# A change to a kernel

A Trainium2 kernel in raw Bass for eight cores. Each change is traced through the code before it is run; then its result is given, and at the end why.

## The inputs

From the reference program:

~~~python
kernel_name = 'mk_vit_tower_postln_d1_tok_img768_r4_0d0924'
~~~

The reference program's inputs, by name, type and shape, before any split over the cores:

~~~text
x: float32 [64, 3, 96, 96]
L0_tok_w: float32 [192, 3, 16, 16]
L0_tok_b: float32 [192]
L0_attn_ln_w: float32 [192]
L0_attn_ln_b: float32 [192]
L0_attn_mf_in_w: float32 [768, 192]
L0_attn_mf_conv_w: float32 [384, 4]
L0_attn_mf_conv_b: float32 [384]
L0_attn_mf_xproj_w: float32 [44, 384]
L0_attn_mf_dt_w: float32 [384, 12]
L0_attn_mf_dt_b: float32 [384]
L0_attn_mf_A_log: float32 [384, 16]
L0_attn_mf_D: float32 [384]
L0_attn_mf_out_w: float32 [192, 384]
L0_attn_mb_in_w: float32 [768, 192]
L0_attn_mb_conv_w: float32 [384, 4]
L0_attn_mb_conv_b: float32 [384]
L0_attn_mb_xproj_w: float32 [44, 384]
L0_attn_mb_dt_w: float32 [384, 12]
L0_attn_mb_dt_b: float32 [384]
L0_attn_mb_A_log: float32 [384, 16]
L0_attn_mb_D: float32 [384]
L0_attn_mb_out_w: float32 [192, 384]
L0_attn_proj_w: float32 [192, 384]
L0_attn_proj_b: float32 [192]
L0_ffn_phi: float32 [192, 64, 1]
L0_ffn_scale: float32 [1]
L0_ffn_w1: float32 [64, 192, 768]
L0_ffn_b1: float32 [64, 768]
L0_ffn_w2: float32 [64, 768, 192]
L0_ffn_b2: float32 [64, 192]
~~~

## The kernel

This version passes the check below. Parts that the changes do not touch are left out, as marked.

~~~python
import concourse.bass as bass
from concourse import mybir
from contextlib import ExitStack
F32, BF16 = mybir.dt.float32, mybir.dt.bfloat16
ALU = mybir.AluOpType
ACT = mybir.ActivationFunctionType
AX = mybir.AxisListType
CORES = 8
ALL_IMAGES, COLORS, SIDE, PATCH = 64, 3, 96, 16
GRID = SIDE // PATCH
M = GRID * GRID
IMAGES = ALL_IMAGES // CORES
T = IMAGES * M
PIXELS = COLORS * PATCH * PATCH
KC = PIXELS // 128
PIECES = 5
PIECE = (CORES - 1) * T // (PIECES - 1)
REST_RING = 3
HALVES = 2
D = 192
DH = D // 2
DI = 2 * D
# ... lines 23 to 29 stand in the diff
XD = SPLIT + DR
BLK = 2 * M
NBLK = T // BLK
EXPERTS, HID = 64, 768
HC = HID // 128
PAIRS = EXPERTS // 2
FOURS = EXPERTS // 4
W1_COLS = 3 * HID
W2_COLS = 2 * HC * D
PAIR_COLS = W1_COLS + W2_COLS
EARLY, MIDDLE, LATE = 7, 1, 3
SLOTS = EARLY + MIDDLE + LATE
# ... lines 42 to 47 left out
BANK = 512
# ... lines 49 to 51 left out
class Tally:
    def __init__(self, sem):
        self.sem, self.n = sem, 0
    def add(self, instruction):
        instruction.then_inc(self.sem, 1)
        self.n += 1
        return self.n
    def settle(self, engine, instruction):
        engine.wait_ge(self.sem, self.add(instruction))
def allocate(nc, stack, buffers, shapes, dtype=F32):
    for name, shape in shapes.items():
        buffers[name] = stack.enter_context(nc.sbuf_tensor(name, shape, dtype))[:]
def semaphores(nc, stack, names):
    return [stack.enter_context(nc.semaphore(name)) for name in names.split()]
def bank(mem, k, cols=BANK, rows=128, off=0):
    return mem.psum[0:rows, k * BANK + off:k * BANK + off + cols]
def two_banks(mem, k, cols, rows=128):
    return mem.psum[0:rows, k * BANK:(k + 2) * BANK].rearrange("p (a t) -> p a t", a=2)[:, :, 0:cols]
def parts(packed, layout):
    out, at = {}, 0
# ... lines 72 to 75 left out
def row_stats(nc, mem, ve, rows_of, made=None, first=1):
    for i in range(NBLK):
        if made and i % 2 == 0:
            ve.wait_ge(made, first + i // 2)
        last = nc.vector.bn_stats(mem.stats[:, i, :], rows_of(i))
    return last
def layernorm_scale(nc, mem, ve, chain, var_ready):
    for i in range(NBLK):
        last = nc.vector.bn_aggr(mem.moments[:, i, :], mem.stats[:, i, :])
    chain.settle(ve, last)
    nc.vector.tensor_scalar(mem.rstd, mem.moments[:, :, 1], 1e-5, None, ALU.add).then_inc(var_ready, 1)
# ... lines 87 to 96 left out
def hold_clock(nc, mem, k, count):
    for _ in range(count):
        nc.tensor.transpose(bank(mem, k, 128), mem.ident, mem.ident)
def load_w1(engine, mem, w, pair, loaded):
    slot = pair % W1_SLOTS
    engine.dma_start(mem.w1_slots[slot], w["experts"][pair][:, 0:W1_COLS]).then_inc(loaded.w1[slot], 16)
def load_w2(engine, mem, w, pair, loaded):
    slot = pair % SLOTS
    engine.dma_start(mem.w2_slots[slot], w["experts"][pair][:, W1_COLS:]).then_inc(loaded.w2[slot], 16)
# ... lines 106 to 108 left out
def patch_stage(nc, mem, w, loaded):
    with ExitStack() as stack:
# ... lines 111 to 127 left out
        def chunk_cols(p, half=None):
            step = KC // HALVES
            return slice(0, KC * tokens(p)) if half is None else slice(half * step * tokens(p), (half + 1) * step * tokens(p))
        def high(p, half=None):
            return upper_halves(mem.x[p][:, chunk_cols(p, half)])
        def rest(p, half=None):
            return mem.x_rest[p % REST_RING][:, chunk_cols(p, half)]
        def middle(p, half=None):
            return upper_halves(rest(p, half))
        def low(p, half=None):
# ... lines 138 to 143 left out
        with nc.Block() as block:
            @block.sync
            def _(sp):
# ... lines 147 to 156 left out
            def _(pool):
# ... lines 158 to 171 left out
            def _(act):
# ... lines 173 to 193 left out
                for half in range(2):
                    act.wait_ge(cols_made, half + 1)
                    nc.scalar.activation(mem.hT[:, half, :], bank(mem, 2 + half, T, DH), ACT.Identity,
                                         bias=mem.ln_b[:, half:half + 1], scale=mem.ln_w[:, half:half + 1]).then_inc(cols_kept, 1)
                act.wait_ge(cols_kept, 2)
            @block.vector
            def _(ve):
                chain = Tally(chain_sem)
                def split(p):
                    ve.wait_ge(x_loaded[p], 16)
                    if p >= REST_RING:
                        ve.wait_ge(acc_made, p - REST_RING + 1)
                    for half in range(HALVES):
                        raw = mem.x[p][:, chunk_cols(p, half)]
                        nc.vector.tensor_tensor(rest(p, half), raw, high(p, half), ALU.subtract).then_inc(rest_made, 1)
                    for half in range(HALVES):
                        ve.wait_ge(rest_made, HALVES * p + half + 1)
                        nc.vector.tensor_tensor(low(p, half), rest(p, half), middle(p, half), ALU.subtract).then_inc(low_made, 1)
# ... lines 212 to 231 left out
                for half in range(2):
                    raw, peak, scale, inverse = mem.tok_raw[:, half], *(x[:, half:half + 1] for x in (mem.wq_max, mem.wq_scale, mem.wq_inv))
# ... lines 234 to 279 left out
            def _(pe):
# ... lines 281 to 302 left out
                nc.tensor.matmul(bank(mem, 4, NARROW, BLK, WIDE), mem.wq_scale[0:NARROW, 1:2].broadcast_to([NARROW, BLK]),
                                 mem.ident[0:NARROW, 0:NARROW], start=False, stop=True, skip_group_check=True).then_inc(ws_made, 1)
# ... lines 305 to 323 left out
                for p in range(PIECES):
# ... lines 325 to 329 left out
                    for kind, of in enumerate((high, middle, low)):
                        if kind == 1:
                            pe.wait_ge(rest_made, HALVES * (p + 1))
# ... lines 333 to 342 left out
                nc.tensor.transpose(bank(mem, 6, 128, 1), mem.one_max, mem.ident).then_inc(spread, 1)
# ... lines 344 to 355 left out
                for half in range(2):
                    for i in range(NBLK):
                        last = nc.tensor.transpose(bank(mem, 2 + half, BLK, DH, i * BLK), mem.hn[:, i, half * DH:(half + 1) * DH],
                                                   mem.ident[0:BLK, 0:BLK])
# ... lines 360 to 386 stand in the diff
            return tile.rearrange("p (c t) -> p c t", c=CH)
        def images(tile):
# ... lines 389 to 398 stand in the diff
            return mem.psum[:, IN_BANK * BANK:IN_BANK * BANK + W]
        with nc.Block() as block:
            @block.sync
# ... lines 402 to 422 stand in the diff
                            at = (2 * d + part) * 2 * DI + col
                            last = nc.tensor.matmul(out, mem.in_wT[:, at:at + 128], mem.hT[:, part, :], start=part == 0, stop=part == 1)
                    elif kind == "xd":
                        pe.wait_ge(silu_done, (d + 1) * CH)
                        for k in range(CH):
                            at = (d * CH + k) * XD
                            last = nc.tensor.matmul(out[0:XD], mem.xproj_wT[:, at:at + XD], chunk(mem.u[d], k), start=k == 0, stop=k == CH - 1)
                    else:
# ... lines 431 to 437 stand in the diff
                    if u >= 1:
                        pe.wait_ge(in_made, u)
                    nc.tensor.matmul(bank(mem, B_BANK, T), mem.pick[:, n:n + 1].broadcast_to([SPLIT, 128]), mem.split[d],
                                     start=True, stop=True).then_inc(b_made, 1)
                def spread_c(u):
                    d, n = divmod(u, NS)
                    if u >= 1:
                        pe.wait_ge(c_kept, u)
                    nc.tensor.matmul(bank(mem, C_BANK, T), mem.pick[:, NS + n:NS + n + 1].broadcast_to([SPLIT, 128]), mem.split[d],
                                     start=True, stop=True).then_inc(c_made, 1)
                def add_y(u):
                    d, n = divmod(u, NS)
                    if u < UNITS - 1:
                        pe.wait_ge(z_made, u + 1)
# ... lines 452 to 465 stand in the diff
                def out_product(d, c, i):
                    pe.wait_ge(gated, 2 * d + (1 if c == 0 else 2))
                    step = nc.tensor.matmul(out_psum(i), mem.gated[d][:, c * T + i * BLK:c * T + (i + 1) * BLK],
# ... lines 469 to 471 left out
                def first_output(k):
                    if k < NBLK:
                        residual(k)
                    elif k < (1 + CH) * NBLK:
# ... lines 476 to 502 stand in the diff
                for k in range(NS - 3, (1 + CH) * NBLK):
                    first_output(k)
                for i in range(NBLK):
                    out_product(1, 0, i)
                for i in range(NBLK):
                    for c in range(1, CH):
                        step = out_product(1, c, i)
                    if i % 2 == 1:
                        step.then_inc(out_made, 1)
            @block.scalar
            def _(act):
                def start_conv(d, c):
                    act.wait_ge(made, job("u", d, c) + 1)
# ... lines 516 to 562 stand in the diff
                    act.wait_ge(c_made, u + 1)
                    if u >= C_ROWS:
# ... lines 565 to 620 stand in the diff
            def _(ve):
                chain, tap = Tally(ve_chain), Tally(tap_chain)
                def taps(d):
                    tap_at = [0] * CH
                    for c, k in ((0, 1), (0, 2), (1, 1), (0, 3), (1, 2), (2, 1), (1, 3), (2, 2), (2, 3)):
                        if k == 1:
                            ve.wait_ge(conv_started, d * CH + c + 1)
# ... lines 628 to 632 left out
                        step = nc.vector.scalar_tensor_tensor(tile[:, :, now], raw[:, :, then], mem.conv_w[:, at:at + 1],
                                                              tile[:, :, now], ALU.mult, ALU.add)
                        if k < 3:
                            tap_at[c] = tap.add(step)
                        else:
# ... lines 638 to 668 stand in the diff
                        ve.wait_ge((dtu0_ready, dtu1_ready)[d], 1)
                    ve.wait_ge(b_made, u + 1)
                    if u >= 1:
                        ve.wait_ge(scanned, u)
                    row = bank(mem, B_BANK, T).unsqueeze(1).broadcast_to([128, CH, T])
                    nc.vector.tensor_tensor(chunks(in_psum()), chunks(mem.dtu[d]), row, ALU.mult).then_inc(in_made, 1)
                def scan(u):
                    ve.wait_ge(in_made, u + 1)
                    ve.wait_ge(decayed, u + 1)
                    if u >= FLOWS:
                        d, n = divmod(u - FLOWS, NS)
                        if n == NS - 1:
# ... lines 681 to 719 stand in the diff
                ve.wait_ge(scanned, UNITS)
                ve.wait_ge(c_kept, UNITS)
                for c in range(CH):
                    tile = chunk(mem.flow[(UNITS - 1) % FLOWS], c)
                    nc.vector.tensor_tensor(tile, tile, mem.c_row[(UNITS - 1) % C_ROWS], ALU.mult).then_inc(last_z_made, 1)
# ... lines 725 to 734 left out
        last = nc.vector.tensor_copy(mem.xs[:, pairs, 2 * e, e * IMAGES:(e + 1) * IMAGES].rearrange("p n (a i) -> p n a i", i=2), wide[:, e, pairs])
# ... lines 736 to 739 left out
        half = slice(e * 64, (e + 1) * 64)
        last = nc.scalar.activation(mem.xs[half, pairs, 1, e * IMAGES:(e + 1) * IMAGES].rearrange("p n (a i) -> p n a i", i=2),
                                    narrow[half, pairs], ACT.Copy)
    return last
def route_stage(nc, mem, w, loaded):
    with ExitStack() as stack:
        (chain_sem, var_ready, std_ready, normed, xn_ready, xn_turned, xn_kept, l_made, lc_made,
         tok_shift, tok_exp, slot_shift, slot_exp, d_ready, d_turned, d_masked, mask_made, c_ready, xs_made) = semaphores(
# ... lines 748 to 752 left out
        lc_psum = bank(mem, 5, NBLK * EXPERTS, BLK).rearrange("p (a n) -> p a n", a=NBLK)
        d_psum = bank(mem, 6, NBLK * EXPERTS, BLK).rearrange("p (a n) -> p a n", a=NBLK)
        c_psum = bank(mem, C_TURNED_BANK, T, EXPERTS)
# ... lines 756 to 761 stand in the diff
                sp.wait_ge(xs_made, 1)
                load_w2(sp, mem, w, SLOTS - 1, loaded)
            @block.gpsimd
            def _(pool):
# ... lines 766 to 776 left out
            def _(ve):
                chain = Tally(chain_sem)
# ... lines 779 to 782 left out
                for i in range(NBLK):
                    nc.vector.tensor_scalar(mem.xn[:, i, :], sums(mem, i), mem.moments[:, i, 0:1], mem.norm[:, i:i + 1],
                                            ALU.subtract, ALU.mult).then_inc(xn_ready, 1)
# ... lines 786 to 796 left out
                nc.vector.tensor_tensor(eT, lT, over_tokens, ALU.subtract).then_inc(tok_shift, 1)
                ve.wait_ge(lc_made, 1)
                chain.settle(ve, nc.vector.tensor_reduce(mem.slot_stat, lc_psum, AX.X, ALU.max))
                nc.vector.tensor_tensor(lc_psum, lc_psum, over_slots, ALU.subtract).then_inc(slot_shift, 1)
# ... lines 801 to 803 left out
                nc.vector.tensor_tensor(eT, eT, over_tokens, ALU.mult).then_inc(d_ready, 1)
# ... lines 805 to 809 left out
                for i in range(2):
                    nc.vector.tensor_scalar(mem.d_pair[:, :, :, i, :], d_psum.rearrange("p a (n e) -> p a e n", e=2), mem.mask[:, i:i + 1],
                                            None, ALU.mult).then_inc(d_masked, 1)
                nc.vector.tensor_tensor(mem.c_soft, lc_psum, over_slots, ALU.mult).then_inc(c_ready, 1)
# ... lines 814 to 816 left out
            def _(act):
# ... lines 818 to 820 left out
                for half in range(2):
                    act.wait_ge(xn_turned, half + 1)
                    nc.scalar.activation(mem.xnT[:, half, :], turn_psum[half], ACT.Copy).then_inc(xn_kept, 1)
# ... lines 824 to 831 left out
            def _(pe):
# ... lines 833 to 870 left out
def expert_stage(nc, mem, w, out, loaded):
    with ExitStack() as stack:
# ... lines 873 to 877 left out
        with nc.Block() as block:
            @block.sync
            def _(sp):
# ... lines 881 to 902 left out
            def _(pe):
# ... lines 904 to 967 left out
                def bias():
# ... lines 969 to 988 left out
            def _(act):
# ... lines 990 to 994 left out
                def keep_ys(g):
# ... lines 996 to 998 left out
                    nc.scalar.activation(mem.ys, bank(mem, DOWN_BANK, D), ACT.Copy).then_inc(ys_kept, 1)
                lay_narrow(nc, mem, slice(2, PAIRS)).then_inc(narrow_laid, 1)
                nc.scalar.activation(mem.cT, bank(mem, C_TURNED_BANK, T, EXPERTS), ACT.Copy).then_inc(c_kept, 1)
# ... lines 1002 to 1009 left out
            def _(ve):
                chain = Tally(chain_sem)
                lay_wide(nc, mem, slice(2, PAIRS)).then_inc(wide_laid, 1)
                for g in range(FOURS):
# ... lines 1014 to 1020 left out
                    for hh in range(2):
                        for a in range(2):
# ... lines 1023 to 1025 left out
                            nc.vector.tensor_tensor(dst.rearrange("p t (e b) -> p t e b", e=2), src.rearrange("p t (e b) -> p t e b", e=2),
                                                    b1.unsqueeze(3).broadcast_to([128, 3, 2, IMAGES]), ALU.add).then_inc(biased, 1)
# ... lines 1028 to 1030 left out
                    nc.vector.tensor_tensor(mem.share.rearrange("p (b t) -> p b t", t=M), bank(mem, SHARE_BANK, T).rearrange("p (b t) -> p b t", t=M),
                                            mem.owner.unsqueeze(2).broadcast_to([128, IMAGES, M]), ALU.mult).then_inc(share_kept, 1)
# ... lines 1033 to 1035 left out
def build(nc, w, out):
    buffers = {}
    with ExitStack() as stack:
        buffers["psum"] = stack.enter_context(nc.psum_tensor("psum", [128, 8 * BANK], F32))[:]
# ... lines 1040 to 1047 left out
        size = KC * PIECE
        buffers["x_rest"] = [early[:, k * size:(k + 1) * size] for k in range(REST_RING)]
        lows = early[:, REST_RING * size:REST_RING * size + X_COLS // 2].bitcast(BF16)
        buffers["x_low"] = [lows[:, 0:KC * T]] + [lows[:, KC * (T + p * PIECE):KC * (T + (p + 1) * PIECE)] for p in range(PIECES - 1)]
        assert REST_RING * size + X_COLS // 2 <= EARLY * PAIR_COLS - X_COLS
        slots = [early[:, s * PAIR_COLS:(s + 1) * PAIR_COLS] for s in range(EARLY)]
# ... lines 1054 to 1060 stand in the diff
        assert 3 * W >= W1_COLS
        allocate(nc, mixer, buffers, {
# ... lines 1063 to 1069 stand in the diff
                "tok_raw": [128, 2, PIXELS], "packout": [DH, sum(PACKOUT.values())], "ones": [128, 128], "tok_ab": [128, 2],
                "wq_max": [128, 2], "wq_scale": [128, 2], "wq_inv": [128, 2], "f_max": [128, 2, PIECES - 1], "f_min": [128, 2, PIECES - 1],
                "ends": [128, 2, 2], "one_max": [128, 1], "own_peak": [BLK, 1], "top_max": [1, 1], "q_scale": [BLK, 1], "q_inv": [BLK, 1],
                "ws_row": [BLK, D], "b_row": [BLK, D], "h": [BLK, NBLK, D], "hn": [BLK, NBLK, D], "proj_bias": [BLK, D],
                "phi_sq": [DH, 2 * EXPERTS], "phi_n2": [DH, EXPERTS], "phi_scale": [DH, 1]})
# ... lines 1075 to 1090 stand in the diff
        buffers["xnT"] = last[0:DH, cut:cut + 2 * T].rearrange("p (h t) -> p h t", h=2)
        buffers["eT"] = last[0:EXPERTS, cut + 2 * T:cut + 3 * T]
        assert cut + 3 * T <= W2_COLS
        rows = buffers["rows"][0:BLK]
# ... lines 1095 to 1102 stand in the diff
            "ys": [128, D], "share": [128, T]})
        at = 0
        for name, cols in (("up_out", HID // 2), ("biased", HC * 32), ("hidden", HC * 32)):
# ... lines 1106 to 1108 left out
        mem = type("Memory", (), buffers)
        loaded = type("Loaded", (), {part: semaphores(nc, stack, " ".join(f"loaded_{part}_{s}" for s in range(W1_SLOTS)))
# ... lines 1111 to 1123 left out
    def both(name, p, turn=False):
# ... lines 1125 to 1165 left out
~~~

## The check

Each version is built for the chip and then run in the instruction-level simulator with its race detector on. The run must end, and the outputs must be finite and agree with the reference within bounds. A version can fail by a data race, a semaphore race, a deadlock, NaN or inf, wrong values, a read of memory that it has not written, or a refusal by the build. The simulator fills memory that was never written with NaN and refuses most reads of bytes that still belong to an earlier tile.

## Change 1, to the kernel above

~~~diff
--- before.py
+++ after.py
@@ -23,7 +23,7 @@
 CH = DI // 128
 W = CH * T
 HALF = W // 2
-C_ROWS, FLOWS = 3, 3
+C_ROWS, DECAYS, FLOWS = 3, 3, 4
 NS, DR = 16, 12
 BC = 2 * NS
 SPLIT = 3 * BC
@@ -360,27 +360,30 @@
                     last.then_inc(cols_made, 1)
                 hold_clock(nc, mem, 7, 4)
 Y_BANK, B_BANK, C_BANK, IN_BANK = (0, 6), 2, 3, 4
-SKIP_UNITS = (8, 10, 12, 14)
-PRELUDE = ([("u", d, c) for d in range(2) for c in range(CH)] + [("z", 0, 0), ("z", 0, 1), ("xd", 0, 0), ("z", 0, 2)]
-           + [("dt", 0, c) for c in range(CH)] + [("z", 1, 0), ("xd", 1, 0), ("z", 1, 1), ("z", 1, 2)]
-           + [("dt", 1, c) for c in range(CH)])
-READERS = {("u", 0): "v", ("u", 1): "v", ("z", 0): "a", ("z", 1): "a", ("xd", 0): "v", ("xd", 1): "v", ("dt", 0): "av", ("dt", 1): "v"}
+PRELUDE = ([("u", d, c) for d in range(2) for c in range(CH)] + [("z", 0, 0), ("xd", 0, 0)] + [("dt", 0, c) for c in range(CH)])
+READERS = {"u": "v", "z": "a", "xd": "v", "dt": "av"}
+LAZY = ([("z", 0, 1), ("z", 0, 2), ("xd", 1, 0)] + [("dt", 1, c) for c in range(CH)] + [("z", 1, c) for c in range(CH)])
+LAZY_BANK = 6
+PE_LAZY = {3: (2,), 5: (3, 4), 6: (5,), 12: (6, 7), 13: (8,)}
+SKIP_UNITS = {8: (0, 0), 10: (0, 1), NS + 4: (1, 0), NS + 6: (1, 1)}
 def mixer_stage(nc, mem, w, loaded):
     with ExitStack() as stack:
-        (made, act_freed, ve_freed, conv_started, conv_done, tap_chain, silu_done, xd_kept, high_kept, split_ready, exp_done, err_done, less_error,
-         logged, sized, dt0_ready, dt1_ready, dtu0_ready, dtu1_ready, skip_ready, b_made, c_made, c_kept, decayed, in_made,
-         scanned, z_made, last_z_made, y_added, y_whole, zeroed, gated, out_made, ve_chain, rest_made) = semaphores(
+        (made, act_freed, ve_freed, lazy_made, lazy_freed, conv_started, conv_done, tap_chain, silu_done, xd_kept, high_kept, split_ready,
+         split_chain, exp_done, one_made, err_done, less_error, logged, sized, dt0_ready, dt1_ready, dtu0_ready, dtu1_ready, skip_ready,
+         b_made, c_made, c_kept, decayed, in_made, scanned, z_made, last_z_made, y_added, y_whole, zeroed, gate1_ready, gated, out_made,
+         ve_chain, rest_made) = semaphores(
             nc, stack, " ".join("m_" + x for x in (
-                "made act_freed ve_freed conv_started conv_done tap_chain silu xd_kept high_kept split_ready exp err less_error "
-                "logged sized dt0_ready dt1_ready dtu0_ready dtu1_ready skip b_made c_made c_kept decayed in_made "
-                "scanned z_made last_z y_added y_whole zeroed gated out_made ve_chain rest").split()))
+                "made act_freed ve_freed lazy_made lazy_freed conv_started conv_done tap_chain silu xd_kept high_kept split_ready "
+                "split_chain exp one_made err less_error logged sized dt0_ready dt1_ready dtu0_ready dtu1_ready skip "
+                "b_made c_made c_kept decayed in_made scanned z_made last_z y_added y_whole zeroed gate1 gated out_made "
+                "ve_chain rest").split()))
         UNITS = 2 * NS
         def job(*what):
             return PRELUDE.index(what)
         def job_bank(*what):
             return (job(*what) + 6) % 8
         def freed(j, engine):
-            return sum(engine in READERS[kind, d] for kind, d, _ in PRELUDE[:j + 1])
+            return sum(engine in READERS[kind] for kind, _, _ in PRELUDE[:j + 1])
         def chunk(tile, c):
             return tile[:, c * T:(c + 1) * T]
         def chunks(tile):
@@ -389,10 +392,13 @@
             return tile.rearrange("p (b t) -> p b t", t=M)
         def half(tile, a):
             return tile[:, a * HALF:(a + 1) * HALF]
-        def t_exp(d):
-            return mem.flow[2 * d]
-        def t_one(d):
-            return (mem.flow[1], mem.dtu[1])[d]
+        def lazy(*what):
+            return LAZY.index(what)
+        def lazy_bank(*what):
+            return bank(mem, LAZY_BANK + lazy(*what) % 2, T)
+        t_exp = (mem.flow[0], mem.gate[1])
+        t_one = (mem.flow[1], mem.dtu[1])
+        t_log = (mem.flow[2], mem.dtu[1])
         def out_psum(i):
             return bank(mem, i // 2, D, BLK, (i % 2) * D)
         def in_psum():
@@ -402,21 +408,15 @@
             def _(sp):
                 for pair in range(EARLY):
                     load_pair(sp, mem, w, pair, loaded)
-                sp.wait_ge(made, len(PRELUDE))
+                load_w1(sp, mem, w, SLOTS, loaded)
+                sp.wait_ge(lazy_made, len(LAZY))
                 for pair in range(EARLY, EARLY + MIDDLE):
                     load_pair(sp, mem, w, pair, loaded)
-                load_w1(sp, mem, w, SLOTS, loaded)
-                load_w2(sp, mem, w, EARLY + MIDDLE, loaded)
                 sp.wait_ge(gated, 2)
                 load_w1(sp, mem, w, EARLY + MIDDLE, loaded)
             @block.tensor
             def _(pe):
-                def project(j):
-                    kind, d, c = PRELUDE[j]
-                    if j >= 8:
-                        pe.wait_ge(act_freed, freed(j - 8, "a"))
-                        pe.wait_ge(ve_freed, freed(j - 8, "v"))
-                    out = bank(mem, job_bank(kind, d, c), T)
+                def product(out, kind, d, c):
                     if kind in "uz":
                         col = (c + (CH if kind == "z" else 0)) * 128
                         for part in range(2):
@@ -431,7 +431,16 @@
                         pe.wait_ge(xd_kept, d + 1)
                         last = nc.tensor.matmul(out, mem.dt_wT[SPLIT:XD, d * DI + c * 128:d * DI + (c + 1) * 128], mem.xd[d][SPLIT:XD],
                                                 start=True, stop=True)
-                    last.then_inc(made, 1)
+                    return last
+                def project(j):
+                    if j >= 8:
+                        pe.wait_ge(act_freed, freed(j - 8, "a"))
+                        pe.wait_ge(ve_freed, freed(j - 8, "v"))
+                    product(bank(mem, job_bank(*PRELUDE[j]), T), *PRELUDE[j]).then_inc(made, 1)
+                def project_lazy(k):
+                    if k >= 2:
+                        pe.wait_ge(lazy_freed, k - 1)
+                    product(lazy_bank(*LAZY[k]), *LAZY[k]).then_inc(lazy_made, 1)
                 def spread_b(u):
                     d, n = divmod(u, NS)
                     pe.wait_ge(split_ready, d + 1)
@@ -452,14 +461,14 @@
                     for a in range(2):
                         if u == UNITS - 1:
                             pe.wait_ge(last_z_made, CH - 1 + a)
-                        last = nc.tensor.matmul(bank(mem, Y_BANK[d] + a, HALF), mem.ident, half(mem.flow[u % FLOWS], a), start=u == 0, stop=n == NS - 1)
+                        last = nc.tensor.matmul(bank(mem, Y_BANK[d] + a, HALF), mem.ident, half(mem.flow[u % FLOWS], a), start=n == 0, stop=n == NS - 1)
                         if n == NS - 1:
                             last.then_inc(y_whole, 1)
                     if n < NS - 1:
                         last.then_inc(y_added, 1)
                 def add_skip(d, a):
                     pe.wait_ge(skip_ready, d * CH + CH - 1 + a)
-                    nc.tensor.matmul(bank(mem, Y_BANK[d] + a, HALF), mem.ident, half(mem.gated[d], a), start=d == 1, stop=False)
+                    nc.tensor.matmul(bank(mem, Y_BANK[d] + a, HALF), mem.ident, half(mem.gated[d], a), start=False, stop=False)
                 def residual(i):
                     pe.wait_ge(gated, 1)
                     nc.tensor.matmul(out_psum(i), mem.ident[0:BLK, 0:BLK], mem.h2[:, i, :], start=i % 2 == 0, stop=False, skip_group_check=True)
@@ -476,27 +485,27 @@
                         out_product(0, *divmod(k - NBLK, NBLK))
                 for j in range(len(PRELUDE)):
                     project(j)
-                pe.wait_ge(act_freed, freed(job("z", 1, CH - 1), "a"))
-                hold_clock(nc, mem, job_bank("z", 1, CH - 1), 40)
-                pe.wait_ge(act_freed, freed(job("z", 1, 1), "a"))
-                pe.wait_ge(ve_freed, freed(job("z", 1, 1), "v"))
+                for c in range(2):
+                    pe.wait_ge(act_freed, freed(job("dt", 0, c), "a"))
+                    pe.wait_ge(ve_freed, freed(job("dt", 0, c), "v"))
+                    project_lazy(c)
                 spread_b(0)
                 spread_c(0)
-                hold_clock(nc, mem, job_bank("z", 1, CH - 1), 30)
                 for u in range(UNITS):
                     if u + 1 < UNITS:
                         spread_b(u + 1)
+                        spread_c(u + 1)
+                    for k in PE_LAZY.get(u, ()):
+                        project_lazy(k)
                     if u == 1:
                         pe.wait_ge(act_freed, freed(len(PRELUDE) - 1, "a"))
                         pe.wait_ge(ve_freed, freed(len(PRELUDE) - 1, "v"))
-                    if u + 1 < UNITS:
-                        spread_c(u + 1)
+                    if u == NS + 1:
+                        pe.wait_ge(lazy_freed, len(LAZY))
                     if u > 0:
                         add_y(u - 1)
                     if u in SKIP_UNITS:
-                        add_skip(*divmod(SKIP_UNITS.index(u), 2))
-                    if u == 5:
-                        hold_clock(nc, mem, Y_BANK[1], 4)
+                        add_skip(*SKIP_UNITS[u])
                     if NS + 1 < u < UNITS - 1:
                         first_output(u - NS - 2)
                 add_y(UNITS - 1)
@@ -516,47 +525,70 @@
                     nc.scalar.activation(chunk(mem.u[d], c), bank(mem, job_bank("u", d, c), T), ACT.Identity,
                                          bias=mem.conv_b[:, d * CH + c:d * CH + c + 1],
                                          scale=mem.conv_w[:, (d * CH + c) * 4 + 3:(d * CH + c) * 4 + 4]).then_inc(conv_started, 1)
-                def silu_channels(d):
-                    for c in range(CH):
-                        act.wait_ge(conv_done, d * CH + c + 1)
-                        nc.scalar.activation(chunk(mem.u[d], c), chunk(mem.u[d], c), ACT.Silu).then_inc(silu_done, 1)
+                def silu_channel(d, c):
+                    act.wait_ge(conv_done, d * CH + c + 1)
+                    nc.scalar.activation(chunk(mem.u[d], c), chunk(mem.u[d], c), ACT.Silu).then_inc(silu_done, 1)
                 def silu_gate(d, c):
-                    act.wait_ge(made, job("z", d, c) + 1)
-                    nc.scalar.activation(chunk(mem.gate[d], c), bank(mem, job_bank("z", d, c), T), ACT.Silu).then_inc(act_freed, 1)
+                    if (d, c) == (0, 0):
+                        act.wait_ge(made, job("z", 0, 0) + 1)
+                        nc.scalar.activation(chunk(mem.gate[0], 0), bank(mem, job_bank("z", 0, 0), T), ACT.Silu).then_inc(act_freed, 1)
+                    else:
+                        act.wait_ge(lazy_made, lazy("z", d, c) + 1)
+                        nc.scalar.activation(chunk(mem.gate[d], c), lazy_bank("z", d, c), ACT.Silu).then_inc(lazy_freed, 1)
+                def keep_z(c):
+                    act.wait_ge(lazy_made, lazy("z", 1, c) + 1)
+                    act.wait_ge(less_error, 1)
+                    nc.scalar.activation(chunk(mem.gate[1], c), lazy_bank("z", 1, c), ACT.Copy).then_inc(lazy_freed, 1)
+                def silu_kept():
+                    act.wait_ge(lazy_freed, len(LAZY))
+                    nc.scalar.activation(mem.gate[1], mem.gate[1], ACT.Silu).then_inc(gate1_ready, 1)
                 def keep_xd(d):
-                    act.wait_ge(made, job("xd", d, 0) + 1)
-                    xd_psum = bank(mem, job_bank("xd", d, 0), T, XD)
+                    if d == 0:
+                        act.wait_ge(made, job("xd", 0, 0) + 1)
+                        xd_psum = bank(mem, job_bank("xd", 0, 0), T, XD)
+                    else:
+                        act.wait_ge(lazy_made, lazy("xd", 1, 0) + 1)
+                        xd_psum = lazy_bank("xd", 1, 0)[0:XD]
                     nc.scalar.activation(mem.xd[d][SPLIT:XD], xd_psum[SPLIT:XD], ACT.Copy).then_inc(xd_kept, 1)
                     nc.scalar.activation(mem.split[d], xd_psum[0:SPLIT], ACT.Copy).then_inc(high_kept, 1)
+                    if d == 1:
+                        nc.scalar.activation(mem.xd[1][0:SPLIT], xd_psum[0:SPLIT], ACT.Copy).then_inc(lazy_freed, 1)
                 def skip(d, c):
                     act.wait_ge((dtu0_ready, dtu1_ready)[d], 1)
                     nc.scalar.activation(chunk(mem.gated[d], c), chunk(mem.u[d], c), ACT.Copy,
                                          scale=mem.d_skip[:, d * CH + c:d * CH + c + 1]).then_inc(skip_ready, 1)
-                def sizes():
-                    for c in range(CH):
-                        act.wait_ge(made, job("dt", 0, c) + 1)
-                        nc.scalar.activation(chunk(t_exp(0), c), bank(mem, job_bank("dt", 0, c), T), ACT.Abs,
-                                             bias=mem.dt_b[:, c:c + 1]).then_inc(act_freed, 1)
+                def size(c):
+                    act.wait_ge(made, job("dt", 0, c) + 1)
+                    nc.scalar.activation(chunk(t_exp[0], c), bank(mem, job_bank("dt", 0, c), T), ACT.Abs,
+                                         bias=mem.dt_b[:, c:c + 1]).then_inc(act_freed, 1)
+                def size_and_rest(c):
+                    act.wait_ge(lazy_made, lazy("dt", 1, c) + 1)
+                    dt_psum, bias = lazy_bank("dt", 1, c), mem.dt_b[:, CH + c:CH + c + 1]
+                    nc.scalar.activation(chunk(t_exp[1], c), dt_psum, ACT.Abs, bias=bias).then_inc(sized, 1)
+                    nc.scalar.activation(chunk(mem.dt[1], c), dt_psum, ACT.Relu, bias=bias).then_inc(lazy_freed, 1)
                 def exp_sizes(d):
                     if d == 0:
                         act.wait_ge(act_freed, freed(job("dt", 0, CH - 1), "a"))
                     else:
                         act.wait_ge(sized, CH)
-                    nc.scalar.activation(t_exp(d), t_exp(d), ACT.Exp, scale=(-1.0, 1.0)[d]).then_inc(exp_done, 1)
+                    nc.scalar.activation(t_exp[d], t_exp[d], ACT.Exp, scale=-1.0).then_inc(exp_done, 1)
                 def log_sizes(d):
-                    act.wait_ge(err_done, d + 1)
-                    nc.scalar.activation(t_one(d), t_one(d), ACT.Ln).then_inc(logged, 1)
+                    if d == 0:
+                        act.wait_ge(one_made, 1)
+                    else:
+                        act.wait_ge(err_done, 1)
+                    nc.scalar.activation(t_log[d], t_one[d], ACT.Ln).then_inc(logged, 1)
                 def decay(u):
                     d, n = divmod(u, NS)
                     act.wait_ge((dt0_ready, dt1_ready)[d], 1)
-                    if n < 2:
-                        act.wait_ge(zeroed, 2 * d + n + 1)
+                    if n < DECAYS:
+                        act.wait_ge(zeroed, DECAYS * d + n + 1)
                     live = slice(1, M) if d == 0 else slice(0, M - 1)
-                    if u >= 2:
-                        act.wait_ge(scanned, u - 1)
+                    if u >= DECAYS:
+                        act.wait_ge(scanned, u - DECAYS + 1)
                     for c in range(CH):
                         at = (d * CH + c) * NS + n
-                        last = nc.scalar.activation(images(chunk(mem.decay[u % 2], c))[:, :, live], images(chunk(mem.dt[d], c))[:, :, live],
+                        last = nc.scalar.activation(images(chunk(mem.decay[u % DECAYS], c))[:, :, live], images(chunk(mem.dt[d], c))[:, :, live],
                                                     ACT.Exp, scale=mem.a_neg[:, at:at + 1])
                     last.then_inc(decayed, 1)
                 def keep_c(u):
@@ -565,56 +597,109 @@
                         act.wait_ge(z_made, u - C_ROWS + 1)
                     nc.scalar.activation(mem.c_row[u % C_ROWS], bank(mem, C_BANK, T), ACT.Copy).then_inc(c_kept, 1)
                 act.preload_act_table(ACT.Silu)
-                for d in range(2):
-                    for c in range(CH):
-                        start_conv(d, c)
-                silu_channels(0)
+                for c in range(CH):
+                    start_conv(0, c)
+                start_conv(1, 0)
+                silu_channel(0, 0)
+                start_conv(1, 1)
+                silu_channel(0, 1)
+                silu_channel(0, 2)
+                start_conv(1, 2)
                 silu_gate(0, 0)
-                silu_gate(0, 1)
                 keep_xd(0)
-                silu_gate(0, 2)
-                silu_channels(1)
-                sizes()
-                silu_gate(1, 0)
-                keep_xd(1)
-                silu_gate(1, 1)
-                silu_gate(1, 2)
                 act.preload_act_table(ACT.Exp)
+                for c in range(CH):
+                    size(c)
                 exp_sizes(0)
-                exp_sizes(1)
-                nc.scalar.activation(mem.dt[1], mem.dt[1], ACT.Relu).then_inc(rest_made, 1)
-                for d in range(2):
-                    log_sizes(d)
+                act.preload_act_table(ACT.Ln)
+                log_sizes(0)
+                act.preload_act_table(ACT.Exp)
                 decay(0)
+                decay(1)
                 for u in range(UNITS):
-                    if u < UNITS - 1:
-                        decay(u + 1)
                     keep_c(u)
-                    if 6 <= u < 6 + 2 * CH:
-                        skip(*divmod(u - 6, CH))
+                    if u + 2 < UNITS:
+                        decay(u + 2)
+                    if u == 1:
+                        for c in range(CH):
+                            silu_channel(1, c)
+                        silu_gate(0, 1)
+                        silu_gate(0, 2)
+                        act.preload_act_table(ACT.Exp)
+                    if 2 <= u < 2 + CH:
+                        skip(0, u - 2)
+                    if u == 4:
+                        keep_xd(1)
+                    if u == 6:
+                        size_and_rest(0)
+                        size_and_rest(1)
+                    if u == 7:
+                        size_and_rest(2)
+                        exp_sizes(1)
+                    if u == 11:
+                        act.preload_act_table(ACT.Ln)
+                        log_sizes(1)
+                        act.preload_act_table(ACT.Exp)
+                    if u == 13:
+                        keep_z(0)
+                        keep_z(1)
+                    if u == 14:
+                        keep_z(2)
+                    if NS <= u < NS + CH:
+                        skip(1, u - NS)
+                    if u == NS + 5:
+                        silu_kept()
+                        act.preload_act_table(ACT.Exp)
                 act.preload_act_table(ACT.Sqrt)
             @block.gpsimd
             def _(pool):
+                chain = Tally(split_chain)
+                mid, low = slice(BC, 2 * BC), slice(2 * BC, SPLIT)
                 def z(u):
                     pool.wait_ge(scanned, u + 1)
+                    if NS - DECAYS <= u < NS:
+                        nc.gpsimd.memset(images(mem.decay[u % DECAYS])[:, :, M - 1:M], 0.0).then_inc(zeroed, 1)
                     pool.wait_ge(c_kept, u + 1)
                     nc.gpsimd.tensor_tensor(chunks(mem.flow[u % FLOWS]), chunks(mem.flow[u % FLOWS]),
                                             mem.c_row[u % C_ROWS].unsqueeze(1).broadcast_to([128, CH, T]), ALU.mult).then_inc(z_made, 1)
-                for k in range(2):
+                def lower_parts(d):
+                    chain.settle(pool, nc.gpsimd.tensor_copy(mem.split[d][mid], mem.xd[d][mid]))
+                    chain.settle(pool, nc.gpsimd.tensor_copy(mem.split[d][low], mem.xd[d][low]))
+                    nc.gpsimd.tensor_tensor(mem.split[d][low], mem.xd[d][low], mem.split[d][low], ALU.subtract).then_inc(split_ready, 1)
+                    pool.wait_ge(split_ready, d + 1)
+                for k in range(DECAYS):
                     nc.gpsimd.memset(images(mem.decay[k])[:, :, 0:1], 0.0).then_inc(zeroed, 1)
-                for d in range(2):
-                    pool.wait_ge(err_done, d + 1)
-                    if d == 0:
-                        pool.wait_ge(ve_freed, freed(job("dt", 0, CH - 1), "v"))
-                    else:
-                        pool.wait_ge(rest_made, 1)
-                    nc.gpsimd.tensor_tensor(mem.dt[d], mem.dt[d], t_exp(d), ALU.subtract).then_inc(less_error, 1)
-                pool.wait_ge(logged, 2)
-                pool.wait_ge(less_error, 2)
-                nc.gpsimd.tensor_tensor(mem.dt[1], mem.dt[1], t_one(1), ALU.add).then_inc(dt1_ready, 1)
+                pool.wait_ge(zeroed, DECAYS)
+                pool.wait_ge(ve_freed, freed(job("xd", 0, 0), "v"))
+                lower_parts(0)
                 for u in range(UNITS - 1):
                     z(u)
-                    if u == 4:
+                    if u == 5:
+                        pool.wait_ge(z_made, u + 1)
+                        pool.wait_ge(high_kept, 2)
+                        pool.wait_ge(lazy_freed, lazy("xd", 1, 0) + 1)
+                        chain.settle(pool, nc.gpsimd.tensor_tensor(mem.xd[1][0:SPLIT], mem.xd[1][0:SPLIT], mem.split[1], ALU.subtract))
+                    if u == 6:
+                        pool.wait_ge(z_made, u + 1)
+                        lower_parts(1)
+                    if u == 7:
+                        pool.wait_ge(exp_done, 2)
+                        nc.gpsimd.tensor_scalar(t_one[1], t_exp[1], 1.0, None, ALU.add).then_inc(one_made, 1)
+                    if u == 8:
+                        pool.wait_ge(lazy_freed, lazy("dt", 1, CH - 1) + 1)
+                        nc.gpsimd.tensor_tensor(mem.dt[1], mem.dt[1], t_exp[1], ALU.add).then_inc(rest_made, 1)
+                    if u == 9:
+                        pool.wait_ge(one_made, 2)
+                        pool.wait_ge(rest_made, 1)
+                        nc.gpsimd.tensor_scalar(t_exp[1], t_one[1], 1.0, None, ALU.subtract).then_inc(err_done, 1)
+                    if u == 10:
+                        pool.wait_ge(err_done, 1)
+                        nc.gpsimd.tensor_tensor(mem.dt[1], mem.dt[1], t_exp[1], ALU.subtract).then_inc(less_error, 1)
+                    if u == 12:
+                        pool.wait_ge(logged, 2)
+                        pool.wait_ge(less_error, 1)
+                        nc.gpsimd.tensor_tensor(mem.dt[1], mem.dt[1], t_log[1], ALU.add).then_inc(dt1_ready, 1)
+                    if u == 13:
                         pool.wait_ge(dt1_ready, 1)
                         nc.gpsimd.tensor_tensor(mem.dtu[1], mem.dt[1], mem.u[1], ALU.mult).then_inc(dtu1_ready, 1)
             @block.vector
@@ -638,31 +723,26 @@
                             step.then_inc(conv_done, 1)
                             ve.wait_ge(conv_done, d * CH + c + 1)
                             ve.sem_inc(ve_freed, 1)
-                def split_rest(d):
-                    mid, low = slice(BC, 2 * BC), slice(2 * BC, SPLIT)
-                    ve.wait_ge(high_kept, d + 1)
-                    nc.vector.tensor_tensor(mem.xd[d][0:SPLIT], bank(mem, job_bank("xd", d, 0), T, SPLIT), mem.split[d],
+                def split_rest():
+                    ve.wait_ge(high_kept, 1)
+                    nc.vector.tensor_tensor(mem.xd[0][0:SPLIT], bank(mem, job_bank("xd", 0, 0), T, SPLIT), mem.split[0],
                                             ALU.subtract).then_inc(ve_freed, 1)
-                    ve.wait_ge(ve_freed, freed(job("xd", d, 0), "v"))
-                    nc.vector.tensor_copy(mem.split[d][mid], mem.xd[d][mid])
-                    chain.settle(ve, nc.vector.tensor_copy(mem.split[d][low], mem.xd[d][low]))
-                    nc.vector.tensor_tensor(mem.split[d][low], mem.xd[d][low], mem.split[d][low], ALU.subtract).then_inc(split_ready, 1)
-                def biased_size(c):
-                    ve.wait_ge(made, job("dt", 1, c) + 1)
-                    nc.vector.tensor_scalar(chunk(mem.dt[1], c), bank(mem, job_bank("dt", 1, c), T), mem.dt_b[:, CH + c:CH + c + 1], None,
-                                            ALU.add).then_inc(ve_freed, 1)
-                def less_size(c):
-                    ve.wait_ge(ve_freed, freed(job("dt", 1, c), "v"))
-                    nc.vector.scalar_tensor_tensor(chunk(t_exp(1), c), chunk(mem.dt[1], c), -1.0, chunk(mem.dt[1], c),
-                                                   ALU.mult, ALU.min).then_inc(sized, 1)
                 def rest_of_size(c):
                     ve.wait_ge(act_freed, freed(job("dt", 0, c), "a"))
                     nc.vector.tensor_scalar(chunk(mem.dt[0], c), bank(mem, job_bank("dt", 0, c), T), mem.dt_b[:, c:c + 1], 0.0,
                                             ALU.add, ALU.max).then_inc(ve_freed, 1)
-                def one_plus_exp(d):
-                    ve.wait_ge(exp_done, d + 1)
-                    chain.settle(ve, nc.vector.tensor_scalar(t_one(d), t_exp(d), 1.0, None, ALU.add))
-                    nc.vector.scalar_tensor_tensor(t_exp(d), t_one(d), 1.0, t_exp(d), ALU.subtract, ALU.subtract).then_inc(err_done, 1)
+                def steps():
+                    ve.wait_ge(exp_done, 1)
+                    nc.vector.tensor_scalar(t_one[0], t_exp[0], 1.0, None, ALU.add).then_inc(one_made, 1)
+                    ve.wait_ge(one_made, 1)
+                    chain.settle(ve, nc.vector.scalar_tensor_tensor(t_exp[0], t_one[0], 1.0, t_exp[0], ALU.subtract, ALU.subtract))
+                    ve.wait_ge(ve_freed, freed(job("dt", 0, CH - 1), "v"))
+                    chain.settle(ve, nc.vector.tensor_tensor(mem.dt[0], mem.dt[0], t_exp[0], ALU.subtract))
+                    ve.wait_ge(logged, 1)
+                    nc.vector.tensor_tensor(mem.dt[0], mem.dt[0], t_log[0], ALU.add).then_inc(dt0_ready, 1)
+                    ve.wait_ge(split_ready, 1)
+                    ve.wait_ge(dt0_ready, 1)
+                    nc.vector.tensor_tensor(mem.dtu[0], mem.dt[0], mem.u[0], ALU.mult).then_inc(dtu0_ready, 1)
                 def state_in(u):
                     d, n = divmod(u, NS)
                     if n == 0:
@@ -681,39 +761,25 @@
                             ve.wait_ge(y_whole, 2)
                         else:
                             ve.wait_ge(y_added, u - FLOWS + 1 - d)
-                    if u == 2:
-                        ve.wait_ge(dt1_ready, 1)
                     order = slice(None, None, 1) if u < NS else slice(W - 1, None, -1)
                     tile = mem.flow[u % FLOWS]
-                    nc.vector.tensor_tensor_scan(tile[:, order], mem.decay[u % 2][:, order], in_psum()[:, order], 0.0,
+                    nc.vector.tensor_tensor_scan(tile[:, order], mem.decay[u % DECAYS][:, order], in_psum()[:, order], 0.0,
                                                  ALU.mult, ALU.add).then_inc(scanned, 1)
                 def gate(d, a):
                     ve.wait_ge(y_whole, 2 * d + a + 1)
+                    if d == 0:
+                        ve.wait_ge(lazy_freed, lazy("z", 0, CH - 1) + 1)
+                    else:
+                        ve.wait_ge(gate1_ready, 1)
                     nc.vector.tensor_tensor(half(mem.gated[d], a), bank(mem, Y_BANK[d] + a, HALF), half(mem.gate[d], a), ALU.mult).then_inc(gated, 1)
                 taps(0)
                 taps(1)
-                split_rest(0)
+                split_rest()
                 for c in range(CH):
                     rest_of_size(c)
-                split_rest(1)
-                biased_size(0)
-                biased_size(1)
-                less_size(0)
-                biased_size(2)
-                less_size(1)
-                less_size(2)
-                one_plus_exp(0)
-                one_plus_exp(1)
-                ve.wait_ge(logged, 1)
-                ve.wait_ge(less_error, 1)
-                nc.vector.tensor_tensor(mem.dt[0], mem.dt[0], t_one(0), ALU.add).then_inc(dt0_ready, 1)
-                ve.wait_ge(dt0_ready, 1)
-                nc.vector.tensor_tensor(mem.dtu[0], mem.dt[0], mem.u[0], ALU.mult).then_inc(dtu0_ready, 1)
+                steps()
                 for u in range(UNITS):
                     state_in(u)
-                    if u in (NS - 1, NS):
-                        ve.wait_ge(scanned, u)
-                        nc.vector.memset(images(mem.decay[(u - 1) % 2])[:, :, M - 1:M], 0.0).then_inc(zeroed, 1)
                     scan(u)
                     if u in (NS + 2, NS + 3):
                         gate(0, u - NS - 2)
@@ -756,6 +822,7 @@
         with nc.Block() as block:
             @block.sync
             def _(sp):
+                load_w2(sp, mem, w, EARLY + MIDDLE, loaded)
                 for pair in range(EARLY + MIDDLE + 1, SLOTS - 1):
                     load_pair(sp, mem, w, pair, loaded)
                 load_w1(sp, mem, w, SLOTS - 1, loaded)
@@ -1054,7 +1121,7 @@
         with ExitStack() as prelude:
             allocate(nc, prelude, buffers, {"pack96": [DH, sum(PACK96.values())], "dt_wT": [XD, 2 * DI], "hT": [DH, 2, T]})
             buffers |= parts(buffers["pack96"], PACK96)
-        allocate(nc, stack, buffers, {"middle_slot": [128, MIDDLE * PAIR_COLS], "w1_slot": [128, W1_COLS], "w2_slot": [128, W2_COLS]})
+        allocate(nc, stack, buffers, {"middle_slot": [128, MIDDLE * PAIR_COLS], "w1_slot": [128, W1_COLS]})
         slots += [buffers["middle_slot"]]
         mixer = stack.enter_context(ExitStack())
         allocate(nc, mixer, buffers, {"dt0": [128, W], "dtu0": [128, W], "gate0": [128, W]})
@@ -1063,7 +1130,6 @@
             "pack128": [128, sum(PACK128.values())], "a_neg": [128, 2 * CH * NS], "mix_wT": [128, 2, CH, D], "dtu1": [128, W]})
         allocate(nc, mixer, buffers, {"pick": [SPLIT, BC]}, BF16)
         buffers |= parts(buffers["pack128"], PACK128)
-        buffers["xd"] = [buffers["dtu0"][0:XD, d * T:(d + 1) * T] for d in range(2)]
         buffers["xproj_wT"] = buffers["dtu1"][:, 0:2 * CH * XD]
         with ExitStack() as before:
             allocate(nc, before, buffers, {
@@ -1075,16 +1141,16 @@
             allocate(nc, before, buffers, {"tok_wT": [128, KC, D]}, BF16)
             buffers |= parts(buffers["packout"], PACKOUT)
         with ExitStack() as during:
-            names = ("u0", "u1", "decay0", "decay1", *(f"flow{i}" for i in range(FLOWS)), "dt1", "gate1")
-            allocate(nc, during, buffers, {**{x: [128, W] for x in names}, **{f"c_row{i}": [128, T] for i in range(C_ROWS)}})
+            names = ("u0", "u1", "decay0", "decay1", "flow0", "flow1", "flow2", "flow3", "dt1", "gate1", "decay2")
+            allocate(nc, during, buffers, {**{x: [128, W] for x in names}, **{f"c_row{i}": [128, T] for i in range(C_ROWS)}, "xd1": [XD, T]})
+            buffers["xd"] = [buffers["dtu0"][0:XD, 0:T], buffers["xd1"]]
             allocate(nc, during, buffers, {"split0": [SPLIT, T], "split1": [SPLIT, T]}, BF16)
-        for x, n in (("u", 2), ("decay", 2), ("flow", FLOWS), ("dt", 2), ("dtu", 2), ("gate", 2), ("c_row", C_ROWS), ("split", 2)):
+        for x, n in (("u", 2), ("decay", DECAYS), ("flow", FLOWS), ("dt", 2), ("dtu", 2), ("gate", 2), ("c_row", C_ROWS), ("split", 2)):
             buffers[x] = [buffers[f"{x}{i}"] for i in range(n)]
         buffers["gated"] = buffers["u"]
         mixer.close()
-        late = stack.enter_context(nc.sbuf_tensor("late_slots", [128, W1_COLS + (LATE - 1) * PAIR_COLS], F32))[:]
-        late_w1, late = late[:, 0:W1_COLS], late[:, W1_COLS:]
-        slots += [None] + [late[:, s * PAIR_COLS:(s + 1) * PAIR_COLS] for s in range(LATE - 1)]
+        late = stack.enter_context(nc.sbuf_tensor("late_slots", [128, LATE * PAIR_COLS], F32))[:]
+        slots += [late[:, s * PAIR_COLS:(s + 1) * PAIR_COLS] for s in range(LATE)]
         last = slots[SLOTS - 1][:, W1_COLS:]
         cut = NBLK * D
         buffers["xn"] = last[0:BLK, 0:cut].rearrange("p (i d) -> p i d", i=NBLK)
@@ -1095,8 +1161,8 @@
         cut = NBLK * EXPERTS
         buffers["c_soft"] = rows[:, 0:cut].rearrange("p (i n) -> p i n", i=NBLK)
         buffers["d_pair"] = rows[:, cut:cut + NBLK * 4 * PAIRS].rearrange("p (i e b n) -> p i e b n", i=NBLK, e=2, b=2)
-        buffers["w1_slots"] = [late_w1 if slot is None else slot[:, 0:W1_COLS] for slot in slots] + [buffers["w1_slot"]]
-        buffers["w2_slots"] = [buffers["w2_slot"] if slot is None else slot[:, W1_COLS:] for slot in slots]
+        buffers["w1_slots"] = [slot[:, 0:W1_COLS] for slot in slots] + [buffers["w1_slot"]]
+        buffers["w2_slots"] = [slot[:, W1_COLS:] for slot in slots]
         allocate(nc, stack, buffers, {
             "xs": [128, PAIRS, 3, 2 * IMAGES], "cT": [EXPERTS, T], "mask": [BLK, 2], "owner4": [128, 4, IMAGES], "owner2": [128, 2, IMAGES],
             "owner": [128, IMAGES], "norm": [BLK, NBLK], "tok_stat": [EXPERTS, IMAGES], "slot_stat": [BLK, NBLK],
~~~

### Trace

1. The diff, hunk by hunk.
 - Constants: DECAYS = 3 is new and FLOWS becomes 4.
 - PRELUDE shrinks to u (6), z00, xd0, dt0 (3), 11 jobs. LAZY has 9 jobs on banks 6 and 7. SKIP_UNITS becomes a dict. New semaphores: lazy_made, lazy_freed, split_chain, one_made, gate1_ready.
 - t_exp, t_one, t_log become tuples over flow0, flow1, flow2, gate1, dtu1.
 - SP: load_w1(SLOTS) moves before the lazy_made wait; the load_w2 of pair 8 moves to the route stage.
 - PE: project_lazy, a new unit order, add_y with start=n==0, add_skip with start=False.
 - ACT: new order. GpSimd: the lower parts, most of d=1's dt work, and the zeroing. DVE: steps(), fewer waits.
 - Memory: w2_slot is dropped, xd1 and decay2 are added, and late slots become whole.

2. Semaphore names. The variable tuple has: made, act_freed, ve_freed, lazy_made, lazy_freed, conv_started, conv_done, tap_chain, silu_done, xd_kept, high_kept, split_ready (12); split_chain, exp_done, one_made, err_done, less_error, logged, sized, four dt/dtu, skip_ready (12); b_made, c_made, c_kept, decayed, in_made, scanned, z_made, last_z_made, y_added, y_whole, zeroed, gate1_ready, gated, out_made (14); ve_chain, rest_made (2). That is 40. The strings count 12, 12, 14 and 2, in the same order. They match.

3. Prelude banks: job j uses (j+6)%8. u jobs 0..5 use banks 6,7,0,1,2,3; z00 (6) uses 4; xd0 (7) uses 5; dt0 (8,9,10) uses 6,7,0. Job 8 waits freed(0): v=1, a=0. conv_done increments ve_freed in the order of channels. Job 10 waits v=3, so u(0,2) is done. DVE order for ve_freed is taps(0), taps(1), split_rest, rest_of_size: 6, 7, 8..10, which agrees with job order. On ACT, act_freed is z00 then size(0..2): 1, 2, 3, 4. These agree with freed().

4. PE after the prelude. For c=0: act_freed 2 and ve_freed 8, then lazy 0 (z01) in bank 6. For c=1: 3 and 9, lazy 1 in bank 7. spread_b(0) uses bank 2 (u(1,1), job 4, freed with v=5, covered by 9). spread_c(0) uses bank 3 (job 5, also covered). IN_BANK 4 onward, W = 3*288 = 864 columns, covers banks 4 and 5. They held z00 (read by ACT) and xd0 (read by ACT and DVE). DVE writes in(0) after dtu0_ready, which follows logged(1), which follows ACT's size calls and log in a strict queue with exp_sizes waiting act_freed 4. That covers z00 and, through high_kept, xd0. Y_BANK[0] is 0 and 1: bank 0 held dt(0,2), freed by act 4 and v 10, waited at u==1 before add_y(0).

5. Does the prelude deadlock? dt0 waits xd_kept 1. ACT order: start_conv(0,0..2), start_conv(1,0), silu(0,0), start_conv(1,1), silu(0,1), silu(0,2), start_conv(1,2), silu_gate(0,0), keep_xd(0). taps(0) needs conv_started 3 only; silu(0,0) needs conv_done 1, fine. start_conv(1,1) gives 5, which taps(1) waits for. xd0 needs silu_done 3, z00 precedes it on PE, and u(1,*) jobs are already done. No cycle. silu_done is 3 after d=0, and xd(1) waits 6, which comes at u==1 on ACT.

6. Split for d=0. DVE waits high_kept 1, writes xd0[0:96]. Pool waits ve_freed 7, copies mid and low. keep_xd(0) writes mem.split[0] on ACT (high_kept), ordered through DVE. mem.xd[0] sits in dtu0; dtu0 is written in steps() after split_ready 1 and dt0_ready. The PE reads xd0[96:108] for dt0, done before dt0_ready through rest_of_size waiting made by act_freed. The pool partitions: mid is 32..63, low 64..95, in and out in the same range. Copies are settled by chain. The low subtract waits low's copy; split_ready fires at the subtract; mid was settled. Does spread_b(0) see the high part? By the chain high_kept, ve_freed, split_ready, yes.

7. steps(): exp_done 1, flow1 = flow0 + 1, one_made 1. ACT log_sizes(0) waits one_made 1 and writes flow2 from flow1. DVE writes flow0 while ACT reads flow1: both only read flow1. dt0 is complete under ve_freed 10. Then dt0 - err and dt0 + log. The sign: err = (one-1)-e; dt - err + log. This matches the old form. scan(0) writes flow0, scan(1) flow1, scan(2) flow2; ACT's read of flow1 precedes logged, waited by DVE. one_made is 1 from DVE and then 2 from Pool at u=7, which waits exp_done 2: ordered after 1.

8. decay. decay(0) waits dt0_ready 1, zeroed 1; decay(1) zeroed 2; decay(2) at u=0 zeroed 3. decay2 is its own buffer. For u >= 3 it waits scanned u-2, so scan(u-3) is done. The d=1 part: u=16, n=0 waits zeroed 4, u=17 waits 5, u=18 waits 6. Pool zeroes at z(u) for u in 13,14,15, on decay[1], decay[2], decay[0]. Unit 16 uses 16%3=1, last used by 13: match. 17 uses 2 (14), 18 uses 0 (15). Pool waits scanned u+1 before memset. decay(16) itself is issued at ACT loop u=14, writes columns 0..M-2; the memset writes M-1. decay(15) at u=13 writes buffer 0 columns 1..35; the memset on buffer 0 waits scanned 16. Good. Could ACT's decay(16) starve? z(13) on Pool needs scanned 14 and c_kept 14; keep_c(13) precedes on ACT. decay(16) in loop 14 follows keep_c(14), which waits c_made 15 and z_made 12. Fine.
 Race: column 0 in d=1 is written by decay(16); earlier memset of column 0 precedes by zeroed.

9. Is scan(16)'s read of column M-1 ordered after the memset? scan waits decayed 17, and decay(16) waited zeroed 4. The flow of zeroed to decayed is transitive.

10. keep_c(u) waits c_made u+1 and z_made u-2. PE spread_c(u+1) waits c_kept u+1. At PE loop u: spread_b(u+1) waits in_made u+1, spread_c(u+1) waits c_kept u+1, then lazy, then add_y(u-1) waits z_made u. keep_c(u) needs z_made u-2: available.
 c_kept for u=31: z(31) is done by DVE with c_row[31%3].

11. scan(u) for u >= 4: divmod(u-4, 16). For n < 15 it waits y_added u-4+1-d. At u=4: y_added 1, add_y(0) occurs in PE loop u=1. For u=19: n=15, d=0, waits y_whole 2, add_y(15) in PE loop 16. u=20: d=1, y_added 16; y_added after unit 15 stays 15, unit 16 gives 16. Right.
 PE progress: add_y(u-1) waits z_made u, no dependence on scan u+3. Fine.

12. Lazy timing on PE. u=3: lazy 2 (xd1), waits lazy_freed 1 and silu_done 6. silu_gate(0,1) increments lazy_freed to 1 at ACT u=1, silu_gate(0,2) to 2. u=5: lazy 3 (waits 2) and 4 (waits 3, from keep_xd(1) at ACT u=4); both wait xd_kept 2. u=6: lazy 5 waits 4, from size_and_rest(0) at ACT u=6, which comes after keep_c(6) and decay(8). keep_c(6) needs c_made 7: PE spread_c(6) is in loop 5. decay(8) waits scanned 6: scan(5) needs b_made 6, loop 4. Good. ACT u=7: keep_c(7) needs c_made 8, spread_c(7), in PE loop 6 before project_lazy(5). Good; decay(9) waits scanned 7, scan(6) needs y_added 3 and b 7. Good. PE loop 6's lazy 5 waits for lazy_freed 4. Closed.
 ACT u=6: size_and_rest(1) needs lazy_made 5, from PE loop 5, which waits lazy_freed 3. OK.
 u=12: lazy 6 waits 5, lazy 7 waits 6; u=13: lazy 8 waits 7, given by keep_z(0) at ACT u=13. ACT u=13: keep_c(13) needs c_made 14, PE loop 12 before its lazies. decay(15) waits scanned 13, needs y_added 9, in_made 13. Good. Then keep_z(0) needs lazy_made 7, less_error 1. PE loop 13: spread_b(14) waits in_made 14 and spread_c(14) waits c_kept 14, given. ACT u=14 keep_c(14) needs c_made 15 from loop 13, ahead of lazy. Good.

13. ACT at u=1: silu_channel(1,c) waits conv_done 4..6, done. xd(1) matmul reads xproj_wT, which is dtu1, in PE loop 3. t_one[1] writes dtu1 on Pool at u=7, behind exp_done 2, behind lazy_made: ordered. hT and dt_wT sit in the early "prelude" allocation, which middle_slot later overlays; z lazies need in_wT and hT until lazy 8. SP waits lazy_made 9 before loading pair 7 into middle_slot, as placed. But w1_slot is loaded before that wait. Question: do w1_slot's bytes overlap dt_wT, hT, or pack96?

14. The allocator frees "prelude" and then allocates middle_slot (MIDDLE*PAIR_COLS = 2304 + W2_COLS = 2*6*192 = 2304, so 4608 columns, 18,432 B) followed by w1_slot (9,216 B). The prelude tiles hold dt_wT 768 columns and hT 576 columns, 1,344 together, plus pack96's width. pack96 holds in_wT at 4*2*384... in_wT's index is (2d+part)*768+col, so 4*768 = 3072 columns. Then 4,416 with in_wT alone; pack96 may also hold ln_w, ln_b and similar small entries. 4608 - 4416 = 192 columns remain. The old version waited before loading w1_slot. The entries of PACK96 are left out (lines 49 to 51); ln_b, ln_w are few columns. If the spare 192 columns hold them, w1_slot is disjoint. Whether some large entry is among them the printed lines do not show; the deliberate removal of w2_slot leaves w1_slot directly after middle_slot. Left open.

15. Pool work for d=1. keep_xd(1) writes xd1[96:108], split1 high, and xd1[0:96] (lazy_freed 3). Pool at u=5 waits high_kept 2 and lazy_freed 3: xd - split, bf16 operand and float operand, settled. Then lower_parts(1) with split_ready 2. spread_b(16) waits split_ready 2. The keep order of lazy_freed increments: silu_gate 1,2; xd 3; size 4,5,6; keep_z 7,8,9. All on ACT, monotone.
 u=7: t_one1 = t_exp1 + 1 (dtu1). u=8: lazy_freed 6, dt1 + t_exp (gate1). u=9: t_exp = t_one - 1, waits one_made 2 and rest_made 1 (the reader of t_exp). u=10: dt1 - t_exp. The sum is relu + e - (one-1), equal to relu - err. u=12: waits logged 2; ACT logs at u=11, after keep_c(11) needing z_made 9; Pool's z(10) and err_done at u=9 precede. t_log[1]=dtu1 in place. ACT u=11 waits err_done 1. Pool u=12 issues z(12) first, needing c_kept 13: keep_c(12) is after the log on ACT. No cycle. u=13: dtu1 = dt1*u1, behind dt1_ready.
 decay(16) at ACT u=14 waits dt1_ready 1, Pool u=12. Good. DVE state_in(16) waits dtu1_ready.
 The exp of -|x| replaces exp of min(-x,x): same.

16. gate1 reuse: keep_z waits less_error 1, after which t_exp is dead. silu_kept at ACT u=21 waits lazy_freed 9. DVE gate(1,a) waits gate1_ready. gate(0) at DVE u=18,19 waits lazy_freed 2.

17. skip. gated is u. skip(0,c) at ACT u=2..4 overwrites u0 after dtu0_ready. xd0 consumers of u0 are done. skip(1,c) at u=16..18 waits dtu1_ready; u1's PE reader xd(1) finished. add_skip(0,a) at u=8,10: skip_ready 2, 3. add_skip(1,0) at u=20 waits 5, and u=22 waits 6. ACT loop 16..18 gives 4,5,6. gate(0) overwrites gated[0] after y_whole, which follows add_skip reads.
 PSUM: Y_BANK[1]=6,7. lazy banks free at u==17 by lazy_freed 9, then add_y(16) with start=True clears bits; add_skip with start False accumulates. For d=0, add_y(0) starts at loop 1 and skips at 8, 10. Right. Residual starts from k at u=18: banks 0..3 through out_psum, i//2 for NBLK = 4: banks 0 and 1, gated≥1 wait for residual(0).. Y bank 1 is touched by residual(2) (k=2, u=20) after gated 1 only?

18. residual(i) waits gated 1. residual(2) and (3) write bank 1, which gate(0,1) reads at DVE u=19. PE at loop 20: add_y(19) runs first and waits z_made 20, thus scanned 20. DVE order is scan(18), gate(0,0), scan(19), gate(0,1), with gate issued after scan(19). scanned 20 does not cover gate(0,1). But spread_b(21) in loop 20 waits in_made 21: state_in(20) is issued after gate(0,1) on the strict DVE queue. The race detector's view needs completion: state_in(20) is a later compute instruction of the same engine as gate(0,1), so PE's wait for its increment, in_made 21, covers that earlier read too. This closes.

19. decay(u+2) at ACT and scan(u) waits decayed u+1. keep_c before decay. DVE order across scan(u) and in_psum: state_in waits scanned u. z's read of flow and the scan's overwrite pass through y_added. For state_in(0), mem.dtu0 by dtu0_ready.

20. Gate0 allocated before 'during'; gate(0,1) is written at ACT u=1. rest_made name no longer comes from ACT. err_done is Pool only.

21. Space. Dropped w2_slot is 9,216 B; added flow3 3,456 + decay2 3,456 + xd1 1,152 = 8,064 B. The mixer peak shrinks by 1,152 B. Late becomes 3*18,432 = 55,296 from 46,080, growth equal to the dropped w2_slot. Pair 8's w2 thus sits under the mixer's buffers and loads in the route stage after the block ends. It fits. Its w1 (index 8, EARLY+MIDDLE) is loaded after gated 2 into late slot 0, columns 0..2303, 9,216 B from the mixer's start.

22. That load's target overlays dt0 (3,456), dtu0 (3,456), gate0 (first 2,304 B): the assert 3*W >= W1_COLS, 2592 >= 2304. Readers of dt0 are decay(≤15), dtu0 state_in(≤15), gate0 gate(0). All end by gated 2. The detector path holds through DVE. xd[0] now is alone in dtu0 and finished. The load order moved, w1 of slot index 11%12 = 11, own buffer.

23. Stale bits of the "during" region: xn in last slot etc. lie in W2 of slot 10, route stage only.

24. Weighing. No wait is missing in the new schedule. The riskiest new access is SP's early w1_slot load against hT's tail; in the printed numbers the known prelude tiles end within middle_slot's 18,432 B, and lazy_made 9 guards that slot. Next riskiest is the decay tail zeroing, closed by pool.wait_ge(scanned, u + 1) and zeroed 4..6. The forecast is a pass, with the unseen PACK96 width as the residual doubt.

Verdict before the run: it passes the check (chance of passing: 76 in 100).

### Result

The version passed the check. It also gave the right result on a Trainium2 chip.

## Why change 1 passed

A near version failed with a data race:

~~~text
RaceCondition: Serialization hazard (Pool instruction with Q7 core 2 writing SBUF partitions 32-47 then Pool instruction with Q7 core 0 writing SBUF partitions 32-47): the earlier instruction is Pool instruction #17 and engine Pool is only synchronized with Pool instructions through #14 when the current instruction issues; two Q7 cores both reading, or both writing, the same 16 SBUF partitions at the same time can corrupt data and hang the Pool engine (seen on trn2 hardware). Make the Pool engine wait for the earlier instruction's completion before it issues the current one.
Earlier instruction:
[cut]
~~~

From that version to this one:

~~~diff
--- before.py
+++ after.py
@@ -664,9 +664,11 @@
                                             mem.c_row[u % C_ROWS].unsqueeze(1).broadcast_to([128, CH, T]), ALU.mult).then_inc(z_made, 1)
                 def lower_parts(d):
-                    nc.gpsimd.tensor_copy(mem.split[d][mid], mem.xd[d][mid])
+                    chain.settle(pool, nc.gpsimd.tensor_copy(mem.split[d][mid], mem.xd[d][mid]))
                     chain.settle(pool, nc.gpsimd.tensor_copy(mem.split[d][low], mem.xd[d][low]))
                     nc.gpsimd.tensor_tensor(mem.split[d][low], mem.xd[d][low], mem.split[d][low], ALU.subtract).then_inc(split_ready, 1)
+                    pool.wait_ge(split_ready, d + 1)
                 for k in range(DECAYS):
                     nc.gpsimd.memset(images(mem.decay[k])[:, :, 0:1], 0.0).then_inc(zeroed, 1)
+                pool.wait_ge(zeroed, DECAYS)
                 pool.wait_ge(ve_freed, freed(job("xd", 0, 0), "v"))
                 lower_parts(0)
@@ -674,8 +676,10 @@
                     z(u)
                     if u == 5:
+                        pool.wait_ge(z_made, u + 1)
                         pool.wait_ge(high_kept, 2)
                         pool.wait_ge(lazy_freed, lazy("xd", 1, 0) + 1)
                         chain.settle(pool, nc.gpsimd.tensor_tensor(mem.xd[1][0:SPLIT], mem.xd[1][0:SPLIT], mem.split[1], ALU.subtract))
                     if u == 6:
+                        pool.wait_ge(z_made, u + 1)
                         lower_parts(1)
                     if u == 7:
~~~

The easiest place to break was Pool's partition-sliced work in `lower_parts`. `mid` is partitions 32 to 63, so the copy's core 0 works on 32-47. A Pool instruction starting at partition 0 puts core 2 there.

The near version's message names that pair of cores. Its numbers, #17 with synchronization only through #14, leave three instructions open. That fits the three `memset` calls of `for k in range(DECAYS)`, so the pair is likely the third memset and the first `mid` copy. `z(6)` fits worse, because the settled subtract at `u == 5` stands directly before it.

`pool.wait_ge(ve_freed, ...)` waits for the Vector engine and does not cover the memsets. `pool.wait_ge(zeroed, DECAYS)` does. `pool.wait_ge(z_made, u + 1)` at `u == 6` does the same for `z(6)`. `pool.wait_ge(split_ready, d + 1)` protects the start-0 work that follows `lower_parts`.

The rule on two cores and 16 shared partitions comes from the message. The Trainium skill's GPSIMD engine page adds that consecutive Pool instructions are no barrier between cores. What the near version does on a chip was not run here; the message says such hazards were seen on trn2 hardware.

The trace in hindsight. The forecast was right, but its reasons were incomplete. Step 6 came nearest: it found the copies settled and the ranges "mid is 32..63, low 64..95". It never asked which Q7 core serves those partitions, nor what `pool.wait_ge(zeroed, DECAYS)` and the `z_made` waits protect.



Step 14 rested on the left-out `PACK96`, leaving 4608 - 4416 = 192 columns; the pass leaves no reported race there, without showing the width. Step 22's `11%12` rests on the unprinted `W1_SLOTS`. The simulator reported nothing for step 18's pair.

To carry over. When a change moves partition-sliced work onto Pool, compare the start partitions of neighbouring Pool instructions.
